# A change to a kernel

A Trainium2 kernel in raw Bass. Each change is traced through the code before it is run; then its result is given, and at the end why.

## The inputs

From the reference program:

~~~python
kernel_name = 'mk_gnn_ffn_d1_gnn_r32_be9f9b'
~~~

The reference program's inputs, by name, type and shape:

~~~text
x: float32 [96, 1024]
src: int32 [3072]
dst: int32 [3072]
edge_type_5: int32 [3072]
L0_gnn_edge_type_weights: float32 [4]
L0_gnn_wq: float32 [1024, 1024]
L0_gnn_bq: float32 [1024]
L0_gnn_wk: float32 [1024, 1024]
L0_gnn_bk: float32 [1024]
L0_gnn_wv: float32 [1024, 1024]
L0_gnn_bv: float32 [1024]
L0_gnn_wiq: float32 [1024, 1024]
L0_gnn_biq: float32 [1024]
L0_gnn_wik: float32 [1024, 1024]
L0_gnn_bik: float32 [1024]
L0_gnn_wiv: float32 [1024, 1024]
L0_gnn_biv: float32 [1024]
L0_gnn_wo: float32 [1024, 1024]
L0_gnn_bo: float32 [1024]
L0_ffn_ternary_weight: int32 [1024, 1024]
L0_ffn_bias: float32 [1024]
L0_ffn_act_scale: float32 []
~~~

## The kernel

This version passes the check below.

~~~python
from contextlib import ExitStack
import concourse.bass as bass
from concourse import mybir
ALU = mybir.AluOpType
ACT = mybir.ActivationFunctionType
AX = mybir.AxisListType
F32 = mybir.dt.float32
BF16 = mybir.dt.bfloat16
I32 = mybir.dt.int32
U32 = mybir.dt.uint32
P = 128
N = 96
F = 1024
T = F // P
W = 512
H = 16
D = F // H
HG = 4
E = 3072
EG = 64
EC = E // P
VC = 6
LAYERS = 7
PROJ = LAYERS * T
WO = 6 * T
SLOTS = 24
WAIT_FOR_X = 13
LN_EPS = 1e-5
SCALE = 1.0 / 8.0
QB = 127.0
ROUND = 1.5 * 2.0 ** 23
BIG = 3.0e38
NO_EDGE = -3.0e38
ORDER = (0, 2, 1, 3)
BIAS = 0
BO = 6 * T
FFN_BIAS = 7 * T
ETW = 8 * T
ACTS = ETW + 4
SMALL = ACTS + 1
IDENT = 0
IOTA = IDENT + P
RANK = IOTA + N
DIAG = RANK + 1
CONST = DIAG + N
VOTES_AFTER = (6, 11, 16, 21)
SCORES_AFTER = (32, 33)
ATT_TURN_AFTER = (37, 39, 41, 43)
V_TURN_FROM = 41
EXP_FROM = 33
ATT_COPY_AFTER = (38, 40, 42, 44)
FETCH_AFTER = (7, 12, 17, 22)
EARLY = 4
def gnn_ffn(nc, x_in, x_turned, small, const, edges, w_proj, w_ternary, out):
    ctx = ExitStack()
    with ctx:
        def sb(name, shape, dt=F32):
            return ctx.enter_context(nc.sbuf_tensor(name, shape, dt))
        def sem(name):
            return ctx.enter_context(nc.semaphore(name))
        slots = sb("slots", [P, SLOTS, F])
        w_bf = sb("w_bf", [P, T, F], BF16)
        small_sb = sb("small_sb", [P, SMALL])
        const_sb = sb("const_sb", [P, CONST])
        x = sb("x", [N, F])
        xn = sb("xn", [N, F])
        xn_t = sb("xn_t", [P, T, N])
        x_t = sb("x_t", [P, T, N])
        act_t = sb("act_t", [P, T, N])
        qk2 = sb("qk2", [P, 2 * T, N])
        v2_t = sb("v2_t", [P, T, N])
        v2 = sb("v2", [N, F])
        att = sb("att", [N, H, N])
        att_t = sb("att_t", [N, H, N])
        out_t = sb("out_t", [P, T, N])
        scratch = sb("scratch", [P, W], BF16)
        ln = sb("ln", [N, 16])
        warm = sb("warm", [P, 4])
        neg_max = sb("neg_max", [N, H])
        ssm = sb("ssm", [N, H])
        rsm = sb("rsm", [N, H])
        y = sb("y", [P, T, N])
        sq = sb("sq", [P, T, N])
        all_mean = sb("all_mean", [P, P])
        half_mean = sb("half_mean", [P, P])
        pivot = sb("pivot", [P, N])
        part = sb("part", [P, 3, N])
        less = sb("less", [P, 3, N])
        stat = sb("stat", [P, 8, N])
        base = sb("base", [P, T, N])
        z = sb("z", [P, T, N])
        xi_t = sb("xi_t", [P, T, N], BF16)
        scl = sb("scl", [P, 6])
        res = sb("res", [P, T, N])
        edges_sb = sb("edges_sb", [P, 3 * EC], I32)
        edges_f = sb("edges_f", [P, 3 * EC])
        typ3 = sb("typ3", [P, EC])
        lvl = sb("lvl", [P, EC])
        vote_w = sb("vote_w", [P, EC])
        src_is = sb("src_is", [P, VC, N], BF16)
        src_hot = sb("src_hot", [P, VC, N], BF16)
        dst_hot = sb("dst_hot", [P, VC, N], BF16)
        new_votes = att[:].rearrange("p (g b a) n -> p g b a n", g=4, b=2)
        winner = sb("winner", [N, 2, 2, N])
        code = sb("code", [N, N], U32)
        sixth = sb("sixth", [N, N])
        typ = sb("typ", [N, N])
        is_typ = sb("is_typ", [N, 4, N], U32)
        mask = sb("mask", [N, N])
        wsp = sb("wsp", [N, 8, 4])
        proj_ps = ctx.enter_context(nc.psum_tensor("proj_ps", [P, 2, W], F32))
        turn_ps = ctx.enter_context(nc.psum_tensor("turn_ps", [P, 2, W], F32))
        mid = ctx.enter_context(nc.psum_tensor("mid", [P, 4, W], F32))
        s_x = [sem("s_x0"), sem("s_x1")]
        s_small = sem("s_small")
        s_const = sem("s_const")
        s_edges = sem("s_edges")
        s_x_t = sem("s_x_t")
        landed = [sem(f"landed{j}") for j in range(SLOTS)]
        pool_step = sem("pool_step")
        dve_step = sem("dve_step")
        s_var = sem("s_var")
        s_std = sem("s_std")
        s_xn = sem("s_xn")
        s_xn_turned = sem("s_xn_turned")
        xn_t_first = sem("xn_t_first")
        xn_t_second = sem("xn_t_second")
        chunk_done = sem("chunk_done")
        evacuated = sem("evacuated")
        hot_is = sem("hot_is")
        hot_ready = sem("hot_ready")
        votes_done = sem("votes_done")
        votes_read = sem("votes_read")
        votes_kept = sem("votes_kept")
        s_etw = sem("s_etw")
        s_exp_w = sem("s_exp_w")
        s_scores = sem("s_scores")
        s_max = sem("s_max")
        s_exp = sem("s_exp")
        s_inv = sem("s_inv")
        s_att = sem("s_att")
        s_att_turned = sem("s_att_turned")
        s_att_t = sem("s_att_t")
        v2_turned = sem("v2_turned")
        v2_ready = sem("v2_ready")
        values_done = sem("values_done")
        out_t_ready = sem("out_t_ready")
        base_x = sem("base_x")
        y_ready = sem("y_ready")
        half_sum = sem("half_sum")
        s_pivot_ps = sem("s_pivot_ps")
        s_pivot = sem("s_pivot")
        less_ready = sem("less_ready")
        y_less = sem("y_less")
        squares = sem("squares")
        parts = sem("parts")
        s_mean_ps = sem("s_mean_ps")
        s_msq_ps = sem("s_msq_ps")
        s_mean = sem("s_mean")
        s_limit = sem("s_limit")
        base_out = sem("base_out")
        s_xi = sem("s_xi")
        wbf_pool = sem("wbf_pool")
        wbf_act = sem("wbf_act")
        s_ffn = sem("s_ffn")
        s_fin = sem("s_fin")
        s_out = sem("s_out")
        ident = const_sb[:, IDENT:IDENT + P]
        iota = const_sb[:, IOTA:IOTA + N]
        def four(ap):
            return ap.rearrange("p (t n) -> p t n", t=4)
        def column(j):
            return small_sb[:, j:j + 1]
        block = ctx.enter_context(nc.Block())
        @block.sync
        def _(sp):
            for h in range(2):
                sp.dma_start(x[:, h * W:(h + 1) * W], x_in[:, h * W:(h + 1) * W]).then_inc(s_x[h], 16)
            sp.dma_start(const_sb[:], const).then_inc(s_const, 16)
            for g in range(PROJ + T):
                if g == 2:
                    sp.dma_start(edges_sb[:], edges).then_inc(s_edges, 16)
                if g == WO:
                    sp.dma_start(x_t[:], x_turned).then_inc(s_x_t, 16)
                if g >= SLOTS:
                    sp.wait_ge(chunk_done, g - SLOTS + 1)
                if g < PROJ:
                    sp.dma_start(slots[:, g % SLOTS, :], w_proj[g // T, g % T]).then_inc(landed[g % SLOTS], 16)
                else:
                    sp.dma_start(slots[:, g % SLOTS, :].bitcast(I32),
                                 w_ternary[g - PROJ]).then_inc(landed[g % SLOTS], 16)
            sp.wait_ge(s_fin, 1)
            sp.dma_start(out[:, 0:EARLY, :], res[:, 0:EARLY, :]).then_inc(s_out, 16)
            sp.wait_ge(s_fin, 1 + T - EARLY)
            sp.dma_start(out[:, EARLY:T, :], res[:, EARLY:T, :]).then_inc(s_out, 16)
            sp.wait_ge(s_out, 32)
        @block.gpsimd
        def _(pool):
            steps = [0]
            def step(ins):
                steps[0] += 1
                ins.then_inc(pool_step, 1)
                pool.wait_ge(pool_step, steps[0])
            nc.gpsimd.memset(scratch[:], 0.0)
            nc.gpsimd.memset(winner[:], 0.0)
            nc.gpsimd.memset(mask[:], NO_EDGE)
            nc.gpsimd.memset(half_mean[:], 2.0 / F)
            step(nc.gpsimd.memset(all_mean[:], 1.0 / F))
            pool.wait_ge(s_edges, 16)
            step(nc.gpsimd.tensor_copy(edges_f[:], edges_sb[:]))
            etype = edges_f[:, 2 * EC:3 * EC]
            nc.gpsimd.tensor_scalar(typ3[:], etype, 4.0, 0.5, ALU.is_equal, ALU.mult)
            nc.gpsimd.tensor_scalar(lvl[:], etype, 0.0, 2.5, ALU.is_equal, ALU.mult)
            step(nc.gpsimd.tensor_scalar(vote_w[:], etype, 0.5, 0.5, ALU.mult, ALU.add))
            step(nc.gpsimd.tensor_tensor(lvl[:], lvl[:], typ3[:], ALU.add))
            step(nc.gpsimd.tensor_tensor(lvl[:], lvl[:], vote_w[:], ALU.add))
            pool.wait_ge(s_const, 16)
            step(nc.gpsimd.tensor_scalar(vote_w[:], lvl[:], const_sb[:, RANK:RANK + 1], 1.0, ALU.mult, ALU.mult))
            for i in range(4):
                pool.wait_ge(hot_is, i + 1)
                nc.gpsimd.tensor_tensor(src_hot[:], src_is[:],
                                        vote_w[:, i * VC:(i + 1) * VC].unsqueeze(2).to_broadcast([P, VC, N]),
                                        ALU.mult).then_inc(hot_ready, 1)
            for n in range(4):
                heads = slice(ORDER[n] * HG, (ORDER[n] + 1) * HG)
                pool.wait_ge(s_inv, n + 1)
                nc.gpsimd.tensor_tensor(att[:, heads, :], att[:, heads, :],
                                        rsm[:, heads].unsqueeze(2).to_broadcast([N, HG, N]),
                                        ALU.mult).then_inc(s_att, 1)
            pool.wait_ge(s_x_t, 16)
            pool.wait_ge(s_small, 16)
            nc.gpsimd.tensor_tensor(x_t[:], x_t[:], small_sb[:, BO:BO + T].unsqueeze(2).to_broadcast([P, T, N]),
                                    ALU.add).then_inc(base_x, 1)
            pool.wait_ge(s_pivot, 1)
            pool.wait_ge(base_x, 1)
            nc.gpsimd.tensor_tensor(less[:], x_t[:, 5:T, :], pivot[:].unsqueeze(1).to_broadcast([P, 3, N]),
                                    ALU.subtract).then_inc(less_ready, 1)
            step(nc.gpsimd.tensor_tensor(base[:], pivot[:].unsqueeze(1).to_broadcast([P, T, N]),
                                         small_sb[:, FFN_BIAS:FFN_BIAS + T].unsqueeze(2).to_broadcast([P, T, N]),
                                         ALU.add))
            for j in range(0, T, 2):
                g = PROJ + j
                pool.wait_ge(landed[g % SLOTS], 16 * (g // SLOTS + 1))
                nc.gpsimd.tensor_scalar(w_bf[:, j, :], slots[:, g % SLOTS, :].bitcast(I32), -1.0, 1.0, ALU.add,
                                        ALU.mult).then_inc(wbf_pool, 1)
            pool.wait_ge(y_less, 4)
            nc.gpsimd.tensor_tensor(base[:], base[:], y[:], ALU.add).then_inc(base_out, 1)
        @block.scalar
        def _(act):
            act.dma_start(small_sb[:], small).then_inc(s_small, 16)
            def evacuate(g, dst):
                act.wait_ge(chunk_done, g + 1)
                nc.scalar.activation(dst, proj_ps[:, g % 2, 0:N], ACT.Identity,
                                     bias=column(BIAS + g)).then_inc(evacuated, 1)
            def fetch_votes(i):
                act.wait_ge(votes_done, i + 1)
                act.wait_ge(votes_kept, 3 * i + 3)
                for g in (0, 2):
                    cols = 4 * N if g == 0 else 2 * N
                    nc.scalar.activation(new_votes[:, g:g + 2, :, :, :].rearrange("p g b a n -> p g (b a n)")[:, :, 0:cols],
                                         mid[0:N, g:g + 2, 0:cols], ACT.Copy).then_inc(votes_read, 1)
            def exponentials(n, first):
                act.wait_ge(s_max, n + 1)
                g = ORDER[n]
                for a in range(g * HG + first, g * HG + first + 2):
                    last = nc.scalar.activation(att[:, a, :], att[:, a, :], ACT.Exp, bias=neg_max[:, a:a + 1],
                                                accum_out=ssm[:, a:a + 1])
                if first == 2:
                    last.then_inc(s_exp, 1)
            def att_copy(n):
                g = ORDER[n]
                act.wait_ge(s_att_turned, n + 1)
                nc.scalar.activation(att_t[:, g * HG:(g + 1) * HG, :], four(mid[0:N, g, 0:4 * N]),
                                     ACT.Copy).then_inc(s_att_t, 1)
            act.wait_ge(dve_step, 1)
            nc.scalar.activation(warm[:, 1:2], warm[:, 0:1], ACT.Sqrt)
            act.wait_ge(s_var, 1)
            nc.scalar.activation(ln[:, 14:15], ln[:, 13:14], ACT.Sqrt, bias=warm[0:N, 0:1]).then_inc(s_std, 1)
            act.wait_ge(s_xn_turned, 1)
            nc.scalar.activation(xn_t[:, 0:4, :], four(turn_ps[:, 0, 0:4 * N]), ACT.Copy).then_inc(xn_t_first, 1)
            act.wait_ge(s_etw, 1)
            nc.scalar.activation(wsp[:, 1, :], wsp[:, 0, :], ACT.Exp, scale=-1.0).then_inc(s_exp_w, 1)
            act.wait_ge(s_small, 16)
            for g in range(WO):
                layer, o = g // T, g % T
                if layer % 2 == 0:
                    evacuate(g, act_t[:, o, :])
                elif layer < 5:
                    evacuate(g, qk2[:, layer // 2 * T + o, :])
                else:
                    evacuate(g, v2_t[:, o, :])
                if g in FETCH_AFTER:
                    fetch_votes(FETCH_AFTER.index(g))
                if EXP_FROM <= g < EXP_FROM + 8:
                    n, first = (g - EXP_FROM) // 2, (g - EXP_FROM) % 2 * 2
                    exponentials(n, first)
                if g in ATT_COPY_AFTER:
                    att_copy(ATT_COPY_AFTER.index(g))
            nc.scalar.activation(warm[:, 3:4], warm[:, 0:1], ACT.Sqrt)
            def convert(j):
                g = PROJ + j
                act.wait_ge(landed[g % SLOTS], 16 * (g // SLOTS + 1))
                nc.scalar.activation(w_bf[:, j, :], slots[:, g % SLOTS, :].bitcast(I32), ACT.Copy,
                                     bias=-1.0).then_inc(wbf_act, 1)
            act.wait_ge(s_pivot_ps, 1)
            nc.scalar.activation(pivot[:], turn_ps[:, 0, 0:N], ACT.Copy).then_inc(s_pivot, 1)
            act.wait_ge(y_less, 1)
            nc.scalar.activation(sq[:, 0:5, :], y[:, 0:5, :], ACT.Square).then_inc(squares, 1)
            for i in range(2):
                act.wait_ge(y_less, 2 + i)
                nc.scalar.activation(sq[:, 5 + i, :], y[:, 5 + i, :], ACT.Square).then_inc(squares, 1)
            convert(1)
            act.wait_ge(y_less, 4)
            nc.scalar.activation(sq[:, 7, :], y[:, 7, :], ACT.Square).then_inc(squares, 1)
            act.wait_ge(s_var, 2)
            nc.scalar.activation(stat[:, 4, :], stat[:, 3, :], ACT.Sqrt).then_inc(s_std, 1)
            for j in (3, 5, 7):
                convert(j)
        @block.tensor
        def _(pe):
            def keep_clock(n):
                for _ in range(n):
                    nc.tensor.matmul(mid[0:N, 3, :], scratch[:, 0:N], scratch[:], start=True, stop=True)
            pe.wait_ge(pool_step, 1)
            keep_clock(WAIT_FOR_X)
            pe.wait_ge(s_const, 16)
            for u in range(T):
                if u % 4 == 0:
                    pe.wait_ge(s_xn, u // 4 + 1)
                mm = nc.tensor.transpose(turn_ps[:, u // 4, (u % 4) * N:(u % 4 + 1) * N], xn[:, u * P:(u + 1) * P],
                                         ident[0:N, 0:N])
                if u % 4 == 3:
                    mm.then_inc(s_xn_turned, 1)
            def weights_landed(g):
                pe.wait_ge(landed[g % SLOTS], 16 * (g // SLOTS + 1))
            def product(g, k, operand):
                for c in range(0, P, D):
                    mm = nc.tensor.matmul(proj_ps[c:c + D, g % 2, 0:N], slots[:, g % SLOTS, k * P + c:k * P + c + D],
                                          operand[:, k, :], start=(k == 0), stop=(k == T - 1))
                return mm
            def project(g):
                layer, o = g // T, g % T
                weights_landed(g)
                if g >= 2:
                    pe.wait_ge(evacuated, g - 1)
                for k in range(T):
                    if g == 0 and k == 0:
                        pe.wait_ge(xn_t_first, 1)
                    if g == 0 and k == 4:
                        pe.wait_ge(xn_t_second, 1)
                    if layer % 2 == 1 and o == 0 and k == T - 1:
                        pe.wait_ge(evacuated, g)
                    mm = product(g, k, xn_t if layer % 2 == 0 else act_t)
                mm.then_inc(chunk_done, 1)
            def votes(i):
                pe.wait_ge(hot_ready, i + 1)
                if i >= 1:
                    pe.wait_ge(votes_read, 2 * i)
                for c in range(VC):
                    pair = c % 2
                    for g in range(2):
                        part_ = slice(EG * g, EG * g + EG)
                        bk = 2 * (c // 2 // 2) + g
                        col = (2 * (c // 2 % 2) + pair) * N
                        mm = nc.tensor.matmul(mid[0:N, bk, col:col + N], src_hot[part_, c, :], dst_hot[part_, c, :],
                                              start=True, stop=True)
                mm.then_inc(votes_done, 1)
            def scores(first):
                for i in range(HG):
                    for g in ORDER[first:first + 2]:
                        par, u = g // 2, (g % 2) * HG + i
                        rows = slice(D * par, D * par + D)
                        mm = nc.tensor.matmul(mid[0:N, g, i * N:(i + 1) * N], qk2[rows, u, :], qk2[rows, T + u, :],
                                              start=True, stop=True)
                        if i == HG - 1:
                            mm.then_inc(s_scores, 1)
            def att_turn(n):
                g = ORDER[n]
                pe.wait_ge(s_att, n + 1)
                for i in range(HG):
                    mm = nc.tensor.transpose(mid[0:N, g, i * N:(i + 1) * N], att[:, g * HG + i, :], ident[0:N, 0:N])
                mm.then_inc(s_att_turned, 1)
            def v_turn(u):
                pe.wait_ge(evacuated, 5 * T + u + 1)
                if u >= 2:
                    pe.wait_ge(v2_ready, u - 1)
                nc.tensor.transpose(turn_ps[0:N, u % 2, 0:P], v2_t[:, u, :], ident).then_inc(v2_turned, 1)
            def weighted_values(u):
                pe.wait_ge(v2_ready, u + 1)
                pe.wait_ge(s_att_t, 2 * (u // HG) + 2)
                if u >= 2:
                    pe.wait_ge(out_t_ready, u - 1)
                for par in range(2):
                    h = 2 * u + par
                    a = (2 * par + u // HG) * HG + u % HG
                    mm = nc.tensor.matmul(mid[D * par:D * par + D, 2 * (u % 2), 0:N], v2[:, h * D:(h + 1) * D],
                                          att_t[:, a, :], start=True, stop=True)
                mm.then_inc(values_done, 1)
            for g in range(WO):
                project(g)
                if g in VOTES_AFTER:
                    votes(VOTES_AFTER.index(g))
                if g == SCORES_AFTER[0]:
                    pe.wait_ge(evacuated, 4 * T)
                    pe.wait_ge(votes_read, 8)
                if g in SCORES_AFTER:
                    first = 2 * SCORES_AFTER.index(g)
                    scores(first)
                if g in ATT_TURN_AFTER:
                    att_turn(ATT_TURN_AFTER.index(g))
                if g >= V_TURN_FROM:
                    v_turn(g - V_TURN_FROM)
                if g >= V_TURN_FROM + 1:
                    weighted_values(g - V_TURN_FROM - 1)
            weights_landed(WO)
            pe.wait_ge(evacuated, WO - 1)
            pe.wait_ge(out_t_ready, 5)
            for k in range(5):
                product(WO, k, out_t)
            v_turn(7)
            weighted_values(6)
            weights_landed(WO + 1)
            pe.wait_ge(evacuated, WO)
            for k in range(5):
                product(WO + 1, k, out_t)
            weighted_values(7)
            pe.wait_ge(out_t_ready, 7)
            for g in (WO, WO + 1):
                for k in (5, 6):
                    product(g, k, out_t)
            pe.wait_ge(out_t_ready, 8)
            for g in (WO, WO + 1):
                product(g, 7, out_t).then_inc(chunk_done, 1)
            for g in range(WO + 2, PROJ):
                weights_landed(g)
                if g < PROJ - 1:
                    pe.wait_ge(y_ready, g - WO - 1)
                else:
                    pe.wait_ge(y_less, 2)
                for k in range(T):
                    mm = product(g, k, out_t)
                mm.then_inc(chunk_done, 1)
                if g == WO + 4:
                    pe.wait_ge(half_sum, 1)
                    nc.tensor.matmul(turn_ps[:, 0, 0:N], half_mean[:], part[:, 0, :], start=True,
                                     stop=True).then_inc(s_pivot_ps, 1)
            pe.wait_ge(parts, 2)
            nc.tensor.matmul(turn_ps[:, 1, 0:N], all_mean[:], part[:, 1, :], start=True, stop=False)
            nc.tensor.matmul(mid[:, 1, 0:N], all_mean[:], part[:, 2, :], start=True, stop=False)
            pe.wait_ge(y_less, 4)
            nc.tensor.matmul(turn_ps[:, 1, 0:N], all_mean[:], y[:, 7, :], start=False, stop=True).then_inc(s_mean_ps, 1)
            pe.wait_ge(squares, 4)
            nc.tensor.matmul(mid[:, 1, 0:N], all_mean[:], sq[:, 7, :], start=False, stop=True).then_inc(s_msq_ps, 1)
            for k in range(T):
                pe.wait_ge(s_xi, k // 4 + 1)
                for o in range(EARLY):
                    if k == 0:
                        if o % 2 == 0:
                            pe.wait_ge(wbf_pool, o // 2 + 1)
                        else:
                            pe.wait_ge(wbf_act, o // 2 + 1)
                    mm = nc.tensor.matmul(mid[:, 0, o * N:(o + 1) * N], w_bf[:, o, k * P:(k + 1) * P], xi_t[:, k, :],
                                          start=(k == 0 and o == 0), stop=(k == T - 1), skip_group_check=True)
            mm.then_inc(s_ffn, 1)
            for o in range(EARLY, T):
                if o % 2 == 0:
                    pe.wait_ge(wbf_pool, o // 2 + 1)
                else:
                    pe.wait_ge(wbf_act, o // 2 + 1)
                ps = proj_ps[:, o % 2, 0:N] if o < EARLY + 2 else mid[:, 2 + o % 2, 0:N]
                for k in range(T):
                    mm = nc.tensor.matmul(ps, w_bf[:, o, k * P:(k + 1) * P], xi_t[:, k, :], start=(k == 0),
                                          stop=(k == T - 1))
                mm.then_inc(s_ffn, 1)
        @block.vector
        def _(dve):
            steps = [0]
            def step(ins):
                steps[0] += 1
                ins.then_inc(dve_step, 1)
                dve.wait_ge(dve_step, steps[0])
            step(nc.vector.memset(warm[:], LN_EPS))
            dve.wait_ge(s_x[0], 16)
            nc.vector.bn_stats(ln[:, 0:6], x[:, 0:W])
            dve.wait_ge(s_x[1], 16)
            step(nc.vector.bn_stats(ln[:, 6:12], x[:, W:F]))
            nc.vector.bn_aggr(ln[:, 12:14], ln[:, 0:12]).then_inc(s_var, 1)
            dve.wait_ge(s_small, 16)
            step(nc.vector.tensor_scalar(wsp[:, 3, :], small_sb[0:N, ETW:ETW + 4], 0.0, None, ALU.max))
            nc.vector.scalar_tensor_tensor(out=wsp[:, 0, :], in0=wsp[:, 3, :], scalar=2.0,
                                           in1=small_sb[0:N, ETW:ETW + 4], op0=ALU.mult,
                                           op1=ALU.subtract).then_inc(s_etw, 1)
            dve.wait_ge(s_std, 1)
            step(nc.vector.reciprocal(ln[:, 15:16], ln[:, 14:15]))
            for h in range(2):
                cols = slice(h * W, (h + 1) * W)
                nc.vector.tensor_scalar(xn[:, cols], x[:, cols], ln[:, 12:13], ln[:, 15:16], ALU.subtract,
                                        ALU.mult).then_inc(s_xn, 1)
            dve.wait_ge(s_xn_turned, 2)
            nc.vector.tensor_copy(xn_t[:, 4:8, :], four(turn_ps[:, 1, 0:4 * N])).then_inc(xn_t_second, 1)
            dve.wait_ge(s_const, 16)
            dve.wait_ge(pool_step, 1)
            step(nc.vector.tensor_copy(winner[:, 0, 0, :], const_sb[0:N, DIAG:DIAG + N]))
            dve.sem_inc(votes_kept, 3)
            dve.wait_ge(pool_step, 6)
            def one_hots(i):
                if i >= 1:
                    dve.wait_ge(votes_done, i)
                nc.vector.tensor_tensor(dst_hot[:], iota.unsqueeze(1).to_broadcast([P, VC, N]),
                                        edges_f[:, EC + i * VC:EC + (i + 1) * VC].unsqueeze(2).to_broadcast([P, VC, N]),
                                        ALU.is_equal)
                nc.vector.tensor_tensor(src_is[:], iota.unsqueeze(1).to_broadcast([P, VC, N]),
                                        edges_f[:, i * VC:(i + 1) * VC].unsqueeze(2).to_broadcast([P, VC, N]),
                                        ALU.is_equal).then_inc(hot_is, 1)
            def keep_votes(i):
                dve.wait_ge(votes_read, 2 * i + 2)
                for b in range(VC // 2):
                    dve.wait_ge(votes_kept, 3 * i + b + 3)
                    dve.nop(nofuse=True)
                    new = new_votes[:, 2 * (b // 2):2 * (b // 2) + 2, b % 2, :, :]
                    nc.vector.copy_predicated(winner[:], new.bitcast(U32), new).then_inc(votes_kept, 1)
            one_hots(0)
            e, zt, zz, poly = wsp[:, 1, :], wsp[:, 5, :], wsp[:, 6, :], wsp[:, 7, :]
            dve.wait_ge(s_exp_w, 1)
            step(nc.vector.tensor_scalar(wsp[:, 2, :], e, 2.0, None, ALU.add))
            step(nc.vector.reciprocal(wsp[:, 2, :], wsp[:, 2, :]))
            step(nc.vector.tensor_tensor(zt, e, wsp[:, 2, :], ALU.mult))
            step(nc.vector.tensor_tensor(zz, zt, zt, ALU.mult))
            step(nc.vector.tensor_scalar(poly, zz, 1.0 / 15.0, None, ALU.mult))
            for n in (13.0, 11.0, 9.0, 7.0, 5.0, 3.0):
                step(nc.vector.scalar_tensor_tensor(out=poly, in0=poly, scalar=1.0 / n, in1=zz, op0=ALU.add, op1=ALU.mult))
            step(nc.vector.scalar_tensor_tensor(out=poly, in0=poly, scalar=1.0, in1=zt, op0=ALU.add, op1=ALU.mult))
            step(nc.vector.scalar_tensor_tensor(out=wsp[:, 4, :], in0=poly, scalar=2.0, in1=wsp[:, 3, :],
                                                op0=ALU.mult, op1=ALU.add))
            for i in range(1, 4):
                one_hots(i)
                keep_votes(i - 1)
            act_scale = small_sb[:, ACTS:ACTS + 1]
            step(nc.vector.tensor_scalar(scl[:, 0:1], act_scale, 1e-5, None, ALU.max))
            step(nc.vector.reciprocal(scl[:, 1:2], scl[:, 0:1]))
            step(nc.vector.tensor_tensor(scl[:, 2:3], act_scale, act_scale, ALU.is_equal))
            step(nc.vector.tensor_scalar(scl[:, 3:4], scl[:, 0:1], BIG, None, ALU.is_lt))
            step(nc.vector.tensor_scalar(scl[:, 4:5], scl[:, 0:1], BIG, None, ALU.min))
            step(nc.vector.tensor_tensor(scl[:, 4:5], scl[:, 4:5], scl[:, 3:4], ALU.mult))
            step(nc.vector.tensor_tensor(scl[:, 4:5], scl[:, 4:5], scl[:, 2:3], ALU.mult))
            keep_votes(3)
            def build_mask():
                dve.wait_ge(votes_kept, 15)
                final = winner[:, 0, 0, :]
                dve.nop(nofuse=True)
                for q in range(1, 4):
                    kept = winner[:, q % 2, q // 2, :]
                    step(nc.vector.copy_predicated(final, kept.bitcast(U32), kept))
                step(nc.vector.tensor_scalar(code[:], final.bitcast(U32), 22, None, ALU.logical_shift_right))
                step(nc.vector.tensor_scalar(sixth[:], code[:], 63.5, 1.0 / 6.0, ALU.subtract, ALU.mult))
                step(nc.vector.tensor_scalar(sixth[:], sixth[:], ROUND, ROUND, ALU.add, ALU.subtract))
                step(nc.vector.scalar_tensor_tensor(out=typ[:], in0=sixth[:], scalar=-6.0, in1=code[:],
                                                    op0=ALU.mult, op1=ALU.add))
                for t in range(4):
                    last = nc.vector.tensor_scalar(is_typ[:, t, :], typ[:], 62.0 + t, None, ALU.is_equal)
                step(last)
                for t in range(4):
                    step(nc.vector.copy_predicated(mask[:], is_typ[:, t, :], wsp[:, 4, t:t + 1].to_broadcast([N, N])))
            build_mask()
            for n in range(4):
                g = ORDER[n]
                heads = slice(g * HG, (g + 1) * HG)
                dve.wait_ge(s_scores, n + 1)
                step(nc.vector.scalar_tensor_tensor(
                    out=att[:, heads, :], in0=four(mid[0:N, g, 0:4 * N]), scalar=SCALE,
                    in1=mask[:].unsqueeze(1).to_broadcast([N, HG, N]), op0=ALU.mult, op1=ALU.add))
                nc.vector.tensor_reduce(neg_max[:, heads], att[:, heads, :], AX.X, ALU.max,
                                        negate=True).then_inc(s_max, 1)
            for n in range(4):
                heads = slice(ORDER[n] * HG, (ORDER[n] + 1) * HG)
                dve.wait_ge(s_exp, n + 1)
                nc.vector.reciprocal(rsm[:, heads], ssm[:, heads]).then_inc(s_inv, 1)
            def values_copy(u):
                dve.wait_ge(v2_turned, u + 1)
                nc.vector.tensor_copy(v2[:, u * P:(u + 1) * P], turn_ps[0:N, u % 2, 0:P]).then_inc(v2_ready, 1)
            def out_copy(u):
                dve.wait_ge(values_done, u + 1)
                nc.vector.tensor_copy(out_t[:, u, :], mid[:, 2 * (u % 2), 0:N]).then_inc(out_t_ready, 1)
            values_copy(0)
            for u in range(1, T):
                values_copy(u)
                out_copy(u - 1)
            out_copy(T - 1)
            dve.wait_ge(base_x, 1)
            for o in range(5):
                dve.wait_ge(chunk_done, WO + o + 1)
                nc.vector.tensor_tensor(y[:, o, :], proj_ps[:, o % 2, 0:N], x_t[:, o, :], ALU.add).then_inc(y_ready, 1)
                if o == 3:
                    dve.wait_ge(y_ready, 4)
                    nc.vector.tensor_reduce(part[:, 0, :], y[:, 0:4, :].rearrange("p t n -> p n t"), AX.X,
                                            ALU.add).then_inc(half_sum, 1)
            dve.wait_ge(s_pivot, 1)
            dve.wait_ge(y_ready, 5)
            nc.vector.tensor_tensor(y[:, 0:5, :], y[:, 0:5, :], pivot[:].unsqueeze(1).to_broadcast([P, 5, N]),
                                    ALU.subtract).then_inc(y_less, 1)
            dve.wait_ge(less_ready, 1)
            for o in (5, 6):
                dve.wait_ge(chunk_done, WO + o + 1)
                nc.vector.tensor_tensor(y[:, o, :], proj_ps[:, o % 2, 0:N], less[:, o - 5, :],
                                        ALU.add).then_inc(y_less, 1)
            dve.wait_ge(y_less, 3)
            nc.vector.tensor_reduce(part[:, 1, :], y[:, 0:7, :].rearrange("p t n -> p n t"), AX.X,
                                    ALU.add).then_inc(parts, 1)
            dve.wait_ge(squares, 3)
            nc.vector.tensor_reduce(part[:, 2, :], sq[:, 0:7, :].rearrange("p t n -> p n t"), AX.X,
                                    ALU.add).then_inc(parts, 1)
            dve.wait_ge(chunk_done, PROJ)
            nc.vector.tensor_tensor(y[:, 7, :], proj_ps[:, 1, 0:N], less[:, 2, :], ALU.add).then_inc(y_less, 1)
            mean, mean_sq, var, bound = stat[:, 0, :], stat[:, 1, :], stat[:, 2, :], stat[:, 6, :]
            dve.wait_ge(s_mean_ps, 1)
            step(nc.vector.tensor_copy(mean, turn_ps[:, 1, 0:N]))
            step(nc.vector.tensor_tensor(mean_sq, mean, mean, ALU.mult))
            dve.wait_ge(s_msq_ps, 1)
            step(nc.vector.scalar_tensor_tensor(out=var, in0=mean_sq, scalar=-1.0, in1=mid[:, 1, 0:N], op0=ALU.mult,
                                                op1=ALU.add))
            nc.vector.tensor_scalar(stat[:, 3, :], var, 0.0, LN_EPS, ALU.max, ALU.add).then_inc(s_var, 1)
            step(nc.vector.tensor_tensor(stat[:, 5, :], var, var, ALU.is_equal))
            step(nc.vector.tensor_scalar(bound, stat[:, 5, :], QB, ROUND, ALU.mult, ALU.add))
            dve.wait_ge(s_std, 2)
            step(nc.vector.reciprocal(stat[:, 7, :], stat[:, 4, :]))
            def over_tiles(ap):
                return ap.unsqueeze(1).to_broadcast([P, 4, N])
            for h in range(2):
                tiles = slice(4 * h, 4 * h + 4)
                step(nc.vector.tensor_tensor(z[:, tiles, :], y[:, tiles, :], over_tiles(mean), ALU.subtract))
                step(nc.vector.scalar_tensor_tensor(out=z[:, tiles, :], in0=z[:, tiles, :], scalar=scl[:, 1:2],
                                                    in1=over_tiles(stat[:, 7, :]), op0=ALU.mult, op1=ALU.mult))
                step(nc.vector.scalar_tensor_tensor(out=z[:, tiles, :], in0=z[:, tiles, :], scalar=ROUND,
                                                    in1=over_tiles(bound), op0=ALU.add, op1=ALU.min))
                nc.vector.tensor_scalar(xi_t[:, tiles, :], z[:, tiles, :], ROUND - QB, ROUND, ALU.max,
                                        ALU.subtract).then_inc(s_xi, 1)
            dve.wait_ge(base_out, 1)
            dve.wait_ge(s_ffn, 1)
            nc.vector.scalar_tensor_tensor(out=res[:, 0:EARLY, :], in0=four(mid[:, 0, 0:EARLY * N]), scalar=scl[:, 4:5],
                                           in1=base[:, 0:EARLY, :], op0=ALU.mult, op1=ALU.add).then_inc(s_fin, 1)
            for o in range(EARLY, T):
                dve.wait_ge(s_ffn, o - EARLY + 2)
                ps = proj_ps[:, o % 2, 0:N] if o < EARLY + 2 else mid[:, 2 + o % 2, 0:N]
                nc.vector.scalar_tensor_tensor(out=res[:, o, :], in0=ps, scalar=scl[:, 4:5], in1=base[:, o, :],
                                               op0=ALU.mult, op1=ALU.add).then_inc(s_fin, 1)
def kernel(x, src, dst, edge_type_5, L0_gnn_edge_type_weights, L0_gnn_wq, L0_gnn_bq, L0_gnn_wk, L0_gnn_bk,
           L0_gnn_wv, L0_gnn_bv, L0_gnn_wiq, L0_gnn_biq, L0_gnn_wik, L0_gnn_bik, L0_gnn_wiv, L0_gnn_biv,
           L0_gnn_wo, L0_gnn_bo, L0_ffn_ternary_weight, L0_ffn_bias, L0_ffn_act_scale):
    import numpy as np
    import concourse.bacc as bacc
    from concourse.bass_utils import run_bass_kernel_spmd
    def chunks(w):
        return np.asarray(w).reshape(T, P, T, P).transpose(0, 3, 2, 1).reshape(T, P, F)
    def edge_columns(a):
        return np.asarray(a).reshape(2, 2, EC // 2, EG).transpose(1, 3, 2, 0).reshape(P, EC)
    small = np.empty((P, SMALL), np.float32)
    for i, b in enumerate((L0_gnn_bq, L0_gnn_biq, L0_gnn_bk, L0_gnn_bik, L0_gnn_bv, L0_gnn_biv, L0_gnn_bo, L0_ffn_bias)):
        small[:, BIAS + i * T:BIAS + (i + 1) * T] = np.asarray(b).reshape(T, P).T
    small[:, ETW:ETW + 4] = np.asarray(L0_gnn_edge_type_weights)[None, :]
    small[:, ACTS] = np.asarray(L0_ffn_act_scale)
    const = np.zeros((P, CONST), np.float32)
    const[:, IDENT:IDENT + P] = np.eye(P)
    const[:, IOTA:IOTA + N] = np.arange(N)[None, :]
    const[:, RANK] = 2.0 ** (3.0 * (np.arange(P) % EG) - 96.0)
    const[:N, DIAG:DIAG + N] = np.eye(N) * 3.0 * 2.0 ** -96
    arrays = {
        "in_x": np.asarray(x),
        "in_x_turned": np.ascontiguousarray(np.asarray(x).reshape(N, T, P).transpose(2, 1, 0)),
        "in_small": small,
        "in_const": const,
        "in_edges": np.ascontiguousarray(np.concatenate([edge_columns(a) for a in (src, dst, edge_type_5)], axis=1)),
        "in_w_proj": np.stack([chunks(w) for w in (L0_gnn_wq, L0_gnn_wiq, L0_gnn_wk, L0_gnn_wik, L0_gnn_wv,
                                                   L0_gnn_wiv, L0_gnn_wo)]),
        "in_w_ternary": np.ascontiguousarray(chunks(L0_ffn_ternary_weight)),
    }
    nc = bacc.Bacc("TRN2", target_bir_lowering=False, num_devices=1)
    aps = [nc.dram_tensor(name, a.shape, mybir.dt.from_np(a.dtype), kind="ExternalInput").ap()
           for name, a in arrays.items()]
    out = nc.dram_tensor("out", (P, T, N), F32, kind="ExternalOutput").ap()
    gnn_ffn(nc, *aps, out)
    r = run_bass_kernel_spmd(nc, [arrays], core_ids=[0])
    return r.results[0]["out"].transpose(2, 1, 0).reshape(N, F)
~~~

## The check

Each version is built for the chip and then run in the instruction-level simulator with its race detector on. The run must end, and the outputs must be finite and agree with the reference within bounds. A version can fail by a data race, a semaphore race, a deadlock, NaN or inf, wrong values, a read of memory that it has not written, or a refusal by the build. The simulator fills memory that was never written with NaN and refuses most reads of bytes that still belong to an earlier tile.

## Change 1, to the kernel above

~~~diff
--- before.py
+++ after.py
@@ -24,7 +24,7 @@
 PROJ = LAYERS * T
 WO = 6 * T
 SLOTS = 24
-WAIT_FOR_X = 13
+WAIT_FOR_X = 8
 LN_EPS = 1e-5
 SCALE = 1.0 / 8.0
 QB = 127.0
@@ -50,8 +50,11 @@
 EXP_FROM = 33
 ATT_COPY_AFTER = (38, 40, 42, 44)
 FETCH_AFTER = (7, 12, 17, 22)
+OWN_BANK = 6
+STD_AFTER = 2
+X_PIECES = (slice(0, 2), slice(2, 5), slice(5, 8))
 EARLY = 4
-def gnn_ffn(nc, x_in, x_turned, small, const, edges, w_proj, w_ternary, out):
+def gnn_ffn(nc, x_turned, small, const, edges, w_proj, w_ternary, out):
     ctx = ExitStack()
     with ctx:
         def sb(name, shape, dt=F32):
@@ -62,8 +65,12 @@
         w_bf = sb("w_bf", [P, T, F], BF16)
         small_sb = sb("small_sb", [P, SMALL])
         const_sb = sb("const_sb", [P, CONST])
-        x = sb("x", [N, F])
-        xn = sb("xn", [N, F])
+        x_less = sb("x_less", [P, T, N])
+        x_sq = sb("x_sq", [P, T, N])
+        x_pair = sb("x_pair", [P, 2, 2, N])
+        x_part = sb("x_part", [P, N])
+        x_std = sb("x_std", [P, N])
+        x_rstd = sb("x_rstd", [P, N])
         xn_t = sb("xn_t", [P, T, N])
         x_t = sb("x_t", [P, T, N])
         act_t = sb("act_t", [P, T, N])
@@ -74,7 +81,6 @@
         att_t = sb("att_t", [N, H, N])
         out_t = sb("out_t", [P, T, N])
         scratch = sb("scratch", [P, W], BF16)
-        ln = sb("ln", [N, 16])
         warm = sb("warm", [P, 4])
         neg_max = sb("neg_max", [N, H])
         ssm = sb("ssm", [N, H])
@@ -112,19 +118,25 @@
         turn_ps = ctx.enter_context(nc.psum_tensor("turn_ps", [P, 2, W], F32))
         mid = ctx.enter_context(nc.psum_tensor("mid", [P, 4, W], F32))
         s_x = [sem("s_x0"), sem("s_x1")]
+        scratch_ready = sem("scratch_ready")
+        x_pairs = sem("x_pairs")
+        s_x_mean = sem("s_x_mean")
+        less_mean = sem("less_mean")
+        x_squares = sem("x_squares")
+        s_x_part = sem("s_x_part")
+        s_x_var = sem("s_x_var")
+        s_x_std = sem("s_x_std")
+        s_x_rstd = sem("s_x_rstd")
+        scaled = sem("scaled")
+        xn_t_ready = sem("xn_t_ready")
         s_small = sem("s_small")
         s_const = sem("s_const")
         s_edges = sem("s_edges")
-        s_x_t = sem("s_x_t")
         landed = [sem(f"landed{j}") for j in range(SLOTS)]
         pool_step = sem("pool_step")
         dve_step = sem("dve_step")
         s_var = sem("s_var")
         s_std = sem("s_std")
-        s_xn = sem("s_xn")
-        s_xn_turned = sem("s_xn_turned")
-        xn_t_first = sem("xn_t_first")
-        xn_t_second = sem("xn_t_second")
         chunk_done = sem("chunk_done")
         evacuated = sem("evacuated")
         hot_is = sem("hot_is")
@@ -175,13 +187,12 @@
         @block.sync
         def _(sp):
             for h in range(2):
-                sp.dma_start(x[:, h * W:(h + 1) * W], x_in[:, h * W:(h + 1) * W]).then_inc(s_x[h], 16)
-            sp.dma_start(const_sb[:], const).then_inc(s_const, 16)
+                sp.dma_start(x_t[:, 4 * h:4 * h + 4, :], x_turned[:, 4 * h:4 * h + 4, :]).then_inc(s_x[h], 16)
             for g in range(PROJ + T):
+                if g == 1:
+                    sp.dma_start(edges_sb[:], edges).then_inc(s_edges, 16)
                 if g == 2:
-                    sp.dma_start(edges_sb[:], edges).then_inc(s_edges, 16)
-                if g == WO:
-                    sp.dma_start(x_t[:], x_turned).then_inc(s_x_t, 16)
+                    sp.dma_start(const_sb[:], const).then_inc(s_const, 16)
                 if g >= SLOTS:
                     sp.wait_ge(chunk_done, g - SLOTS + 1)
                 if g < PROJ:
@@ -201,11 +212,10 @@
                 steps[0] += 1
                 ins.then_inc(pool_step, 1)
                 pool.wait_ge(pool_step, steps[0])
-            nc.gpsimd.memset(scratch[:], 0.0)
+            step(nc.gpsimd.memset(all_mean[:], 1.0 / F))
             nc.gpsimd.memset(winner[:], 0.0)
             nc.gpsimd.memset(mask[:], NO_EDGE)
-            nc.gpsimd.memset(half_mean[:], 2.0 / F)
-            step(nc.gpsimd.memset(all_mean[:], 1.0 / F))
+            step(nc.gpsimd.memset(half_mean[:], 2.0 / F))
             pool.wait_ge(s_edges, 16)
             step(nc.gpsimd.tensor_copy(edges_f[:], edges_sb[:]))
             etype = edges_f[:, 2 * EC:3 * EC]
@@ -221,13 +231,17 @@
                 nc.gpsimd.tensor_tensor(src_hot[:], src_is[:],
                                         vote_w[:, i * VC:(i + 1) * VC].unsqueeze(2).to_broadcast([P, VC, N]),
                                         ALU.mult).then_inc(hot_ready, 1)
+                if i == 0:
+                    pool.wait_ge(s_x_rstd, 1)
+                    nc.gpsimd.tensor_tensor(xn_t[:], x_less[:], x_rstd[:].unsqueeze(1).to_broadcast([P, T, N]),
+                                            ALU.mult).then_inc(xn_t_ready, 1)
             for n in range(4):
                 heads = slice(ORDER[n] * HG, (ORDER[n] + 1) * HG)
                 pool.wait_ge(s_inv, n + 1)
                 nc.gpsimd.tensor_tensor(att[:, heads, :], att[:, heads, :],
                                         rsm[:, heads].unsqueeze(2).to_broadcast([N, HG, N]),
                                         ALU.mult).then_inc(s_att, 1)
-            pool.wait_ge(s_x_t, 16)
+            pool.wait_ge(less_mean, 3)
             pool.wait_ge(s_small, 16)
             nc.gpsimd.tensor_tensor(x_t[:], x_t[:], small_sb[:, BO:BO + T].unsqueeze(2).to_broadcast([P, T, N]),
                                     ALU.add).then_inc(base_x, 1)
@@ -249,6 +263,10 @@
         def _(act):
             act.dma_start(small_sb[:], small).then_inc(s_small, 16)
             def evacuate(g, dst):
+                if g < T:
+                    act.wait_ge(scaled, g + 1)
+                    nc.scalar.activation(dst, dst, ACT.Identity, bias=column(BIAS + g)).then_inc(evacuated, 1)
+                    return
                 act.wait_ge(chunk_done, g + 1)
                 nc.scalar.activation(dst, proj_ps[:, g % 2, 0:N], ACT.Identity,
                                      bias=column(BIAS + g)).then_inc(evacuated, 1)
@@ -274,10 +292,11 @@
                                      ACT.Copy).then_inc(s_att_t, 1)
             act.wait_ge(dve_step, 1)
             nc.scalar.activation(warm[:, 1:2], warm[:, 0:1], ACT.Sqrt)
-            act.wait_ge(s_var, 1)
-            nc.scalar.activation(ln[:, 14:15], ln[:, 13:14], ACT.Sqrt, bias=warm[0:N, 0:1]).then_inc(s_std, 1)
-            act.wait_ge(s_xn_turned, 1)
-            nc.scalar.activation(xn_t[:, 0:4, :], four(turn_ps[:, 0, 0:4 * N]), ACT.Copy).then_inc(xn_t_first, 1)
+            for i, tiles in enumerate(X_PIECES):
+                act.wait_ge(less_mean, i + 1)
+                nc.scalar.activation(x_sq[:, tiles, :], x_less[:, tiles, :], ACT.Square).then_inc(x_squares, 1)
+            act.wait_ge(s_x_var, 1)
+            nc.scalar.activation(x_std[:], turn_ps[:, 1, 0:N], ACT.Sqrt, bias=warm[:, 0:1]).then_inc(s_x_std, 1)
             act.wait_ge(s_etw, 1)
             nc.scalar.activation(wsp[:, 1, :], wsp[:, 0, :], ACT.Exp, scale=-1.0).then_inc(s_exp_w, 1)
             act.wait_ge(s_small, 16)
@@ -312,7 +331,7 @@
             convert(1)
             act.wait_ge(y_less, 4)
             nc.scalar.activation(sq[:, 7, :], y[:, 7, :], ACT.Square).then_inc(squares, 1)
-            act.wait_ge(s_var, 2)
+            act.wait_ge(s_var, 1)
             nc.scalar.activation(stat[:, 4, :], stat[:, 3, :], ACT.Sqrt).then_inc(s_std, 1)
             for j in (3, 5, 7):
                 convert(j)
@@ -321,39 +340,46 @@
             def keep_clock(n):
                 for _ in range(n):
                     nc.tensor.matmul(mid[0:N, 3, :], scratch[:, 0:N], scratch[:], start=True, stop=True)
+            pe.wait_ge(scratch_ready, 1)
+            keep_clock(WAIT_FOR_X)
             pe.wait_ge(pool_step, 1)
-            keep_clock(WAIT_FOR_X)
-            pe.wait_ge(s_const, 16)
-            for u in range(T):
-                if u % 4 == 0:
-                    pe.wait_ge(s_xn, u // 4 + 1)
-                mm = nc.tensor.transpose(turn_ps[:, u // 4, (u % 4) * N:(u % 4 + 1) * N], xn[:, u * P:(u + 1) * P],
-                                         ident[0:N, 0:N])
-                if u % 4 == 3:
-                    mm.then_inc(s_xn_turned, 1)
+            for h in range(2):
+                pe.wait_ge(x_pairs, h + 1)
+                for i in range(2):
+                    mm = nc.tensor.matmul(turn_ps[:, 0, 0:N], all_mean[:], x_pair[:, h, i, :], start=(h == 0 and i == 0),
+                                          stop=(h == 1 and i == 1))
+            mm.then_inc(s_x_mean, 1)
             def weights_landed(g):
                 pe.wait_ge(landed[g % SLOTS], 16 * (g // SLOTS + 1))
             def product(g, k, operand):
+                bank = mid[:, g - 2, 0:N] if 2 <= g < OWN_BANK else proj_ps[:, g % 2, 0:N]
                 for c in range(0, P, D):
-                    mm = nc.tensor.matmul(proj_ps[c:c + D, g % 2, 0:N], slots[:, g % SLOTS, k * P + c:k * P + c + D],
+                    mm = nc.tensor.matmul(bank[c:c + D, :], slots[:, g % SLOTS, k * P + c:k * P + c + D],
                                           operand[:, k, :], start=(k == 0), stop=(k == T - 1))
                 return mm
             def project(g):
                 layer, o = g // T, g % T
                 weights_landed(g)
-                if g >= 2:
+                if OWN_BANK <= g < T:
+                    pe.wait_ge(evacuated, g - OWN_BANK + 1)
+                if g >= T:
                     pe.wait_ge(evacuated, g - 1)
+                if g == 2 * T:
+                    pe.wait_ge(xn_t_ready, 1)
                 for k in range(T):
-                    if g == 0 and k == 0:
-                        pe.wait_ge(xn_t_first, 1)
-                    if g == 0 and k == 4:
-                        pe.wait_ge(xn_t_second, 1)
+                    if g == 0 and k in (0, 2, 5):
+                        pe.wait_ge(less_mean, (0, 2, 5).index(k) + 1)
                     if layer % 2 == 1 and o == 0 and k == T - 1:
                         pe.wait_ge(evacuated, g)
-                    mm = product(g, k, xn_t if layer % 2 == 0 else act_t)
+                    mm = product(g, k, act_t if layer % 2 == 1 else x_less if layer == 0 else xn_t)
                 mm.then_inc(chunk_done, 1)
+                if g == STD_AFTER:
+                    pe.wait_ge(s_x_part, 1)
+                    nc.tensor.matmul(turn_ps[:, 1, 0:N], all_mean[:], x_part[:], start=True, stop=True).then_inc(s_x_var, 1)
             def votes(i):
                 pe.wait_ge(hot_ready, i + 1)
+                if i == 0:
+                    pe.wait_ge(evacuated, OWN_BANK)
                 if i >= 1:
                     pe.wait_ge(votes_read, 2 * i)
                 for c in range(VC):
@@ -479,30 +505,33 @@
                 steps[0] += 1
                 ins.then_inc(dve_step, 1)
                 dve.wait_ge(dve_step, steps[0])
+            nc.vector.memset(scratch[:], 0.0).then_inc(scratch_ready, 1)
             step(nc.vector.memset(warm[:], LN_EPS))
-            dve.wait_ge(s_x[0], 16)
-            nc.vector.bn_stats(ln[:, 0:6], x[:, 0:W])
-            dve.wait_ge(s_x[1], 16)
-            step(nc.vector.bn_stats(ln[:, 6:12], x[:, W:F]))
-            nc.vector.bn_aggr(ln[:, 12:14], ln[:, 0:12]).then_inc(s_var, 1)
+            for h in range(2):
+                dve.wait_ge(s_x[h], 16)
+                nc.vector.tensor_tensor(x_pair[:, h, :, :], x_t[:, 4 * h:4 * h + 2, :], x_t[:, 4 * h + 2:4 * h + 4, :],
+                                        ALU.add).then_inc(x_pairs, 1)
+            dve.wait_ge(s_x_mean, 1)
+            for tiles in X_PIECES:
+                count = tiles.stop - tiles.start
+                nc.vector.tensor_tensor(x_less[:, tiles, :], x_t[:, tiles, :],
+                                        turn_ps[:, 0, 0:N].unsqueeze(1).to_broadcast([P, count, N]),
+                                        ALU.subtract).then_inc(less_mean, 1)
             dve.wait_ge(s_small, 16)
             step(nc.vector.tensor_scalar(wsp[:, 3, :], small_sb[0:N, ETW:ETW + 4], 0.0, None, ALU.max))
             nc.vector.scalar_tensor_tensor(out=wsp[:, 0, :], in0=wsp[:, 3, :], scalar=2.0,
                                            in1=small_sb[0:N, ETW:ETW + 4], op0=ALU.mult,
                                            op1=ALU.subtract).then_inc(s_etw, 1)
-            dve.wait_ge(s_std, 1)
-            step(nc.vector.reciprocal(ln[:, 15:16], ln[:, 14:15]))
-            for h in range(2):
-                cols = slice(h * W, (h + 1) * W)
-                nc.vector.tensor_scalar(xn[:, cols], x[:, cols], ln[:, 12:13], ln[:, 15:16], ALU.subtract,
-                                        ALU.mult).then_inc(s_xn, 1)
-            dve.wait_ge(s_xn_turned, 2)
-            nc.vector.tensor_copy(xn_t[:, 4:8, :], four(turn_ps[:, 1, 0:4 * N])).then_inc(xn_t_second, 1)
+            dve.wait_ge(x_squares, 3)
+            nc.vector.tensor_reduce(x_part[:], x_sq[:].rearrange("p t n -> p n t"), AX.X, ALU.add).then_inc(s_x_part, 1)
             dve.wait_ge(s_const, 16)
-            dve.wait_ge(pool_step, 1)
+            dve.wait_ge(pool_step, 2)
             step(nc.vector.tensor_copy(winner[:, 0, 0, :], const_sb[0:N, DIAG:DIAG + N]))
             dve.sem_inc(votes_kept, 3)
-            dve.wait_ge(pool_step, 6)
+            def scale_columns(g):
+                dve.wait_ge(chunk_done, g + 1)
+                bank = mid[:, g - 2, 0:N] if 2 <= g < OWN_BANK else proj_ps[:, g % 2, 0:N]
+                nc.vector.tensor_tensor(act_t[:, g, :], bank, x_rstd[:], ALU.mult).then_inc(scaled, 1)
             def one_hots(i):
                 if i >= 1:
                     dve.wait_ge(votes_done, i)
@@ -519,7 +548,15 @@
                     dve.nop(nofuse=True)
                     new = new_votes[:, 2 * (b // 2):2 * (b // 2) + 2, b % 2, :, :]
                     nc.vector.copy_predicated(winner[:], new.bitcast(U32), new).then_inc(votes_kept, 1)
+            dve.wait_ge(s_x_std, 1)
+            nc.vector.reciprocal(x_rstd[:], x_std[:]).then_inc(s_x_rstd, 1)
+            dve.wait_ge(s_x_rstd, 1)
+            for g in range(4):
+                scale_columns(g)
+            dve.wait_ge(pool_step, 7)
             one_hots(0)
+            for g in range(4, T):
+                scale_columns(g)
             e, zt, zz, poly = wsp[:, 1, :], wsp[:, 5, :], wsp[:, 6, :], wsp[:, 7, :]
             dve.wait_ge(s_exp_w, 1)
             step(nc.vector.tensor_scalar(wsp[:, 2, :], e, 2.0, None, ALU.add))
@@ -621,7 +658,7 @@
             nc.vector.tensor_scalar(stat[:, 3, :], var, 0.0, LN_EPS, ALU.max, ALU.add).then_inc(s_var, 1)
             step(nc.vector.tensor_tensor(stat[:, 5, :], var, var, ALU.is_equal))
             step(nc.vector.tensor_scalar(bound, stat[:, 5, :], QB, ROUND, ALU.mult, ALU.add))
-            dve.wait_ge(s_std, 2)
+            dve.wait_ge(s_std, 1)
             step(nc.vector.reciprocal(stat[:, 7, :], stat[:, 4, :]))
             def over_tiles(ap):
                 return ap.unsqueeze(1).to_broadcast([P, 4, N])
@@ -664,7 +701,6 @@
     const[:, RANK] = 2.0 ** (3.0 * (np.arange(P) % EG) - 96.0)
     const[:N, DIAG:DIAG + N] = np.eye(N) * 3.0 * 2.0 ** -96
     arrays = {
-        "in_x": np.asarray(x),
         "in_x_turned": np.ascontiguousarray(np.asarray(x).reshape(N, T, P).transpose(2, 1, 0)),
         "in_small": small,
         "in_const": const,
~~~

### Trace

1. The hunks, in order.
- Constants: `WAIT_FOR_X` 13 to 8, new `OWN_BANK`, `STD_AFTER`, `X_PIECES`; `x_in` leaves the signature.
- SBUF: `x`, `xn`, `ln` go; `x_less`, `x_sq`, `x_pair`, `x_part`, `x_std`, `x_rstd` come. Eleven semaphores are added and five removed.
- Sync: `x_t` is loaded first in halves; edges move to g=1, const to g=2.
- Pool: `all_mean` becomes step 1 and `half_mean` step 2; the `xn_t` product is added; `base_x` waits on `less_mean`.
- ACT: squares, `x_std`, and an in-place layer-0 evacuation.
- PE: mean matmuls, `mid` banks for g=2..5, the variance matmul, and a new wait before votes(0).
- DVE: scratch memset, pairs, subtraction, reduce, reciprocal, `scale_columns`; its `pool_step` waits change.
- `s_var` and `s_std` thresholds fall to 1; `in_x` is dropped from the arrays.

2. Space and names. Removed are 4096+4096+64 = 8256 bytes. Added are 3072+3072+1536+3*384 = 8832. Growth is 576 bytes. The tensors sum to about 197,000 bytes per partition, against roughly 212,992 usable. Six more semaphores leave the total below the 256 on the core, of which some are reserved. The host array order x_turned, small, const, edges, w_proj, w_ternary equals the new signature. No remaining line names `x[:`, `xn[:` or `ln[:`.

3. First reads of the new inputs. DVE writes `scratch` and increments `scratch_ready`; PE waits for 1 before `keep_clock`. PE then waits `pool_step` 1, which now belongs to the `all_mean` memset. DVE waits `s_x[h]` 16 before each pair addition. For h=0 it adds tiles 0,1 to 2,3; for h=1, tiles 4,5 to 6,7. The four matmuls into `turn_ps` bank 0 start only at (0,0) and stop at (1,1), so they sum all eight tiles over 128 partitions, times 1/F. That is the mean, repeated on every output partition.

4. Does DVE read that bank while PE writes it? DVE waits `s_x_mean` 1, attached to the fourth matmul. PE goes on to `proj_ps` and `mid`; the variance product goes to `turn_ps` bank 1. Bank 0 is next written by `v_turn(0)`, far behind evacuations that depend on DVE having moved on. Each subtraction has one PSUM input and one SBUF input, which is legal for DVE.

5. Layer 0 operand. The pieces are tiles 0-1, 2-4, 5-7, raising `less_mean` to 1, 2, 3. PE waits for 1 at k=0, 2 at k=2, 3 at k=5. ACT waits for the same counts before its squares. Thus `x_less` is written before either reads it, and nothing overwrites it.

6. Variance and a possible cycle. ACT raises `x_squares` to 3, DVE reduces `x_sq` into `x_part`, and PE multiplies it after project(2). Projects 0, 1 and 2 have no `evacuated` wait, so PE arrives. ACT computes the square root from bank 1 with `warm[:, 0:1]` = LN_EPS, written before `dve_step` 1. DVE waits `s_x_std`, takes the reciprocal, and waits `s_x_rstd` 1 before using it. That wait matters: the Trainium skill's VectorE page says its DRAIN does not make a same-engine read after write safe. Before this, DVE waits only for small, const and `pool_step` 2, none of which depends on ACT's evacuations. No cycle appears.

7. Pool step numbers. `all_mean` 1, `half_mean` 2, `edges_f` 3, first `vote_w` 4, two `lvl` additions 5 and 6, final `vote_w` 7. `typ3` and the first `lvl` product are issued before the step-4 operation, as before. DVE's wait 2 covers the winner memset by the same following-step pattern; its wait 7 reaches every edge read. PE no longer covers `half_mean` with its first wait. Is it ordered? PE's wait for `hot_ready` follows Pool's waited step 2, long before WO+4, so it is.

8. Bank reuse in layer 0. g=0,1 use `proj_ps` 0,1; g=2,3,4,5 use `mid` 0,1,2,3; g=6,7 return to `proj_ps` 0,1. At g=6 PE waits `evacuated` 1, at g=7, 2. ACT increments only after `scaled` g+1, hence after DVE read the old bank. At g=8 the wait is 7, covering g=6; at g=9 it is 8, covering g=7. The `keep_clock` writes in `mid` bank 3 precede g=5 on PE, and the PE page states that matmuls complete in program order.

9. Could votes(0) overwrite a `mid` bank still being read? It writes all four banks after project(6). The line `pe.wait_ge(evacuated, OWN_BANK)` waits 6, so scaling of g=0..5, all four `mid` banks included, has finished. Later votes keep their `votes_read` waits.

10. Deadlock around votes(0). It needs `hot_ready` 1 and `evacuated` 6. DVE scales 0..3, waits `pool_step` 7, issues `one_hots(0)`, then scales 4..7. Columns 4 and 5 need `chunk_done` 5 and 6, both before the votes; column 6 needs 7, also before. Column 7 needs 8, which PE supplies after votes(0). Pool needs only `hot_is` 1 for `hot_ready` 1, and `s_x_rstd` comes from a DVE instruction issued earlier. ACT enters `fetch_votes(0)` only after g=7, when PE has issued the votes. The queue advances at each point.

11. `act_t` and layer 1. DVE writes tile g and raises `scaled`; ACT adds bias in place. Project(8) reads tiles 0..6 after `evacuated` 7 and tile 7 after 8. The algebra is W times centred x, times rstd per column, plus bias, matching projection of the normalised x. Layer 2 rewrites tile o only after `chunk_done` 17+o, beyond all layer-1 reads.

12. `xn_t` for layers 2 and 4. Pool waits `s_x_rstd`, whose DVE producer follows the `x_squares` wait and thus all `x_less` writes. PE waits `xn_t_ready` at g=16. Layer 4 starts later on PE. All operands are SBUF, legal for Pool.

13. Lost waits. PE no longer waits `s_const`, but `ident` is first used in `att_turn` after `s_att`; Pool reached that past its own const wait. Pool changes `x_t` only after `less_mean` 3; by then DVE has finished pair additions and subtractions, with the loads behind them. `s_var` and `s_std` each have one producer left, and both waits are 1. Sync's `chunk_done` thresholds remain valid, since each project still increments once.

14. Weighing. The riskiest access is DVE reading `mid` for columns 2..5 beside votes(0), and the `OWN_BANK` wait closes it. The shifted `pool_step` counts also agree. Variance from centred squares leaves rounding differences only, with no expected numerical fault. The forecast is a pass.

Verdict before the run: it passes the check (chance of passing: 91 in 100).

### Result

The version passed the check. It also gave the right result on a Trainium2 chip.

## Why change 1 passed

A near version deadlocked:

~~~text
DeadlockException: Deadlock detected!
simulate(): machine quiescent with 18 timeline(s) still parked — deadlock:
  core 0 I-1600: parked on SemWait { wait: SyncWait { sync_type: semaphore, id: 178, ant_name: Some("s_xi"), wait_mode: sem_ge_imm, wait_value: Some(1), wait_reg: None }, receive_overhead_ns: 12 }
  core 0 I-161: parked on SemWait { wait: SyncWait { sync_type: semaphore, id: 182, ant_name: Some("s_fin"), wait_mode: sem_ge_imm, wait_value: Some(1), wait_reg: None }, receive_overhead_ns: 0 }
[cut]
~~~

From that version to this one:

~~~diff
--- before.py
+++ after.py
@@ -332,5 +332,5 @@
             act.wait_ge(y_less, 4)
             nc.scalar.activation(sq[:, 7, :], y[:, 7, :], ACT.Square).then_inc(squares, 1)
-            act.wait_ge(s_var, 2)
+            act.wait_ge(s_var, 1)
             nc.scalar.activation(stat[:, 4, :], stat[:, 3, :], ACT.Sqrt).then_inc(s_std, 1)
             for j in (3, 5, 7):
@@ -529,5 +529,4 @@
             step(nc.vector.tensor_copy(winner[:, 0, 0, :], const_sb[0:N, DIAG:DIAG + N]))
             dve.sem_inc(votes_kept, 3)
-            dve.wait_ge(pool_step, 7)
             def scale_columns(g):
                 dve.wait_ge(chunk_done, g + 1)
@@ -555,4 +554,5 @@
             for g in range(4):
                 scale_columns(g)
+            dve.wait_ge(pool_step, 7)
             one_hots(0)
             for g in range(4, T):
@@ -659,5 +659,5 @@
             step(nc.vector.tensor_tensor(stat[:, 5, :], var, var, ALU.is_equal))
             step(nc.vector.tensor_scalar(bound, stat[:, 5, :], QB, ROUND, ALU.mult, ALU.add))
-            dve.wait_ge(s_std, 2)
+            dve.wait_ge(s_std, 1)
             step(nc.vector.reciprocal(stat[:, 7, :], stat[:, 4, :]))
             def over_tiles(ap):
~~~

The change deletes the first layer norm's `.then_inc(s_var, 1)` on `bn_aggr` and its `Sqrt` with `.then_inc(s_std, 1)`. Both semaphores were shared with the second norm, which now holds their only increments. So `act.wait_ge(s_var, 1)` and `dve.wait_ge(s_std, 1)` must ask for 1, and they do.

The near version kept 2 at both places. ACT would wait for `s_var` to reach 2 while the single `tensor_scalar` into `stat[:, 3, :]` gives 1. The `Sqrt` into `stat[:, 4, :]` is never issued, `s_std` stays at 0, and DVE stops before the reciprocal. `s_xi` is then never raised, which fits I-1600 parked on `s_xi` at 1 (likely PE) and I-161 parked on `s_fin` at 1 (likely sync). The cut part of the message presumably holds the ACT and DVE waits.

The moved `dve.wait_ge(pool_step, 7)` is not the cause. Pool's first seven steps need only its own steps, `s_edges` and `s_const`, so either position is reachable.

The rule comes from the code: a `wait_ge` threshold cannot exceed the increments that remain. The passing kernel before the change had two of each, so 2 was right there.

The trace in hindsight. The forecast was right. Step 13 decided it: "`s_var` and `s_std` each have one producer left, and both waits are 1", a true recount. Step 14 ranked the `mid` reuse as riskiest; step 9's wait of 6 does cover columns 0 to 5.

Step 6, "DVE waits only for small, const and `pool_step` 2", is false. DVE also waits for `s_x[h]`, `s_x_mean`, `x_squares` and `s_x_std`, besides its own `dve_step`; none depends on an evacuation, so its conclusion stands. Step 10, "Pool needs only `hot_is` 1", is false too: `s_edges` 16 and `s_const` 16 come first.

Step 7 rested the `winner` memset on a "following-step pattern" without a rule. The pass settles this for the checker.

To carry over. When a change removes one of two stages that raise the same semaphore, recount the remaining increments and compare them with every later wait on it, including waits far from the edited stage.
